# A change to a kernel

A Trainium2 kernel in Tile. Each change is traced through the code before it is run; then its result is given, and at the end why.

## The inputs

The reference program's inputs, by name, type and shape:

~~~text
L0_attn_x: float32 [4, 512, 512]
L0_attn_Wq: float32 [512, 512]
L0_attn_bq: float32 [512]
L0_attn_Wk: float32 [512, 512]
L0_attn_bk: float32 [512]
L0_attn_Wv: float32 [512, 512]
L0_attn_bv: float32 [512]
L0_attn_Wo: float32 [512, 512]
L0_attn_bo: float32 [512]
L0_ffn_gate_cp: float32 [8134]
L0_ffn_up_cp: float32 [8134]
L0_ffn_down_cp: float32 [8134]
~~~

## The kernel

This version passes the check below. Parts that the changes do not touch are left out, as marked.

~~~python
import math
from collections import deque
from contextlib import ExitStack
import numpy as np
import concourse.bass as bass
import concourse.tile as tile
from concourse import mybir
from concourse.masks import make_identity
from concourse._compat import with_exitstack
F32 = mybir.dt.float32
I32 = mybir.dt.int32
AF = mybir.ActivationFunctionType
ALU = mybir.AluOpType
PSUM = bass.MemoryType.PSUM
P = 128
B, S, D, H = 4, 512, 512, 16
HD = D // H
INTER = 2048
EPS = 1e-5
NB = D // P
NTT = B * NB
NG = 4
NHG = H // NG
NEG = -3.0e38
LAG = 3
BIG = 3.4e38
SLOPES = [2.0 ** (-8.0 / H * (h + 1)) for h in range(H)]
NSAMP = INTER * D
NCTRL = max(16, int(NSAMP / 128.9))
GRID = np.linspace(0.0, NCTRL - 1.0, NSAMP, dtype=np.float64)
SEG = np.clip(np.floor(GRID).astype(np.int64), 0, NCTRL - 2)
NCG = 8
NCD = 20
# ... lines 34 to 40 stand in the diff
def control_parts(rows, cols, nc):
    seg = SEG.reshape(rows, cols)
    f = GRID.reshape(rows, cols) - seg
    f2, f3 = f * f, f * f * f
    h = (
        0.5 * (-f + 2.0 * f2 - f3),
        0.5 * (2.0 - 5.0 * f2 + 3.0 * f3),
        0.5 * (f + 4.0 * f2 - 3.0 * f3),
        0.5 * (f3 - f2),
    )
    rel = seg - seg[:, :1]
    assert rel.min() >= 0 and rel.max() + 4 <= nc
    phi = np.zeros((rows, nc, cols))
    rr, cc = np.meshgrid(np.arange(rows), np.arange(cols), indexing="ij")
    for k in range(4):
        phi[rr, rel + k, cc] = h[k]
    points = np.clip(seg[:, :1] - 1 + np.arange(nc)[None, :], 0, NCTRL - 1)
    return phi, rel, points
def first_knots(rows, cols):
    start = GRID.reshape(rows, cols)[:, 0]
    return (np.floor(start) + 1.0 - start) / (GRID[1] - GRID[0])
def pieces(rel, knot, rows):
    late = (np.ptp(knot[rows]) > 64.0) & (knot[rows] < 64.0)
    return rel[rows] - late[:, None]
def mixed(piece):
    return np.nonzero(piece.max(axis=0) != piece.min(axis=0))[0]
def cubics(samples):
    s = np.asarray(samples, np.float64)
    half = max(0.5 * np.ptp(s), 1.0)
    v = np.vander((s - s.mean()) / half, min(4, len(s)), increasing=True)
    return np.linalg.qr(v)[0]
def runs(samples):
    s = np.sort(np.asarray(samples, np.int64))
    return np.split(s, np.nonzero(np.diff(s) != 1)[0] + 1) if len(s) else []
def matched(options, room):
    owner = {}
    def place(i, seen):
        for slot in ((r, k) for r in options[i] for k in range(room[r])):
            if slot not in seen:
                seen.add(slot)
                if slot not in owner or place(owner[slot], seen):
                    owner[slot] = i
                    return True
        return False
    for i in range(len(options)):
        place(i, set())
    got = np.full(len(options), -1)
    for (r, _), i in owner.items():
        got[i] = r
# ... lines 90 to 125 stand in the diff
    phi, rel, points = control_parts(INTER, D, NCG)
    knot = first_knots(INTER, D)
    piece = [pieces(rel, knot, order[g]) for g in range(NRT)]
    coef = np.zeros((NRT, P, NCG, 2 * Q32))
    stretch = np.zeros((P, len(LINKS), NRT * 4))
    for g in range(NRT):
        mix = mixed(piece[g])
        mine = phi[order[g]]
        at = {}
        for w in range(NW4):
            for e in range(NW):
                at[window(g, w) + e] = w // 2 * Q32 + w % 2 * NW + e
        assert all(s in at for s in mix)
        for s in mix:
            coef[g, :, :, at[s]] = mine[:, :, s]
        for r in runs(np.setdiff1d(np.arange(D), mix)):
            assert not np.diff(piece[g][0, r]).any()
            n = sum(window(g, w) + NW // 2 < r[0] for w in range(NW4))
            basis = cubics(r)
            whole = np.zeros((D, 4))
            whole[r, : basis.shape[1]] = basis
            for k in range(basis.shape[1]):
                part, row = divmod(k * NST + n, 2 * NST)
                coef[g, :, :, part * Q32 + 2 * NW + row] = mine[:, :, r] @ basis[:, k]
            for x, (s, q) in enumerate(LINKS):
                if s == n:
                    stretch[:, x, 4 * g : 4 * g + 4] = whole[q * P : (q + 1) * P]
# ... lines 153 to 203 stand in the diff
        s[(h % NG) * HD : (h % NG + 1) * HD, h // NG] = 1.0 / math.sqrt(HD) / SLOPES[h]
# ... lines 205 to 229 stand in the diff
        if ins.engine == mybir.EngineType.SP:
            continue
        if ins.engine in last:
            tc.add_manual_dep(
                ins,
                last[ins.engine],
                mybir.DependencyInfo(mybir.DependencyClass.NoSync, mybir.DependencyReason.DATA),
                reason="in order",
            )
        last[ins.engine] = ins.name
@with_exitstack
def block_kernel(
    ctx: ExitStack,
    tc: tile.TileContext,
    xT: bass.AP,
    cols: bass.AP,
    Wo: bass.AP,
    xp: bass.AP,
    Wqp: bass.AP,
    Wkp: bass.AP,
    Wvp: bass.AP,
    rowpts: bass.AP,
    downpts: bass.AP,
# ... lines 253 to 259 stand in the diff
    nc = tc.nc
    xpf = xp.rearrange("b s d -> (b s) d")
    keep = ctx.enter_context(tc.tile_pool(name="keep", bufs=1))
    dram = ctx.enter_context(tc.tile_pool(name="dram", bufs=1, space=bass.MemoryType.DRAM))
    mid = [dram.tile([P, S], F32, name=f"mid{j}") for j in range(NTT)]
    xnT = {}
    samples = [dram.tile([D + Q32, S], F32, name=f"samples{b}") for b in range(B)]
# ... lines 267 to 274 stand in the diff
    stretcht = keep.tile([P, len(LINKS), NRT * 4], F32, name="stretcht")
    ident = keep.tile([P, P], F32, name="ident")
    make_identity(nc, ident)
    wp = ctx.enter_context(tc.tile_pool(name="woset", bufs=1))
    xpp = ctx.enter_context(tc.tile_pool(name="xp", bufs=1))
    ctp = ctx.enter_context(tc.tile_pool(name="ctxT", bufs=1))
    xtp = ctx.enter_context(tc.tile_pool(name="xt", bufs=3))
    wsb = {}
    def load_w(name, w, pool):
        wsb[name] = pool.tile([P, NB, D], F32, name=f"w{name}")
        nc.sync.dma_start(out=wsb[name], in_=w.rearrange("(c p) d -> p c d", p=P))
    bcol = wp.tile([P, 5, NHG], F32, name="bcol")
# ... lines 287 to 294 stand in the diff
        def load():
            xt.append(xtp.tile([P, S], F32, name="xt"))
            nc.sync.dma_start(out=xt[0], in_=xT[b, r * P : (r + 1) * P, :])
        def go():
            ps = pool.tile([P, S], F32, name=tag)
            for c in range(NB):
                nc.tensor.matmul(
                    ps,
                    lhsT=wsb["o"][:, c, r * P : (r + 1) * P],
                    rhs=ctxT[b][:, c, :],
                    start=(c == 0),
                    stop=(c == NB - 1),
                )
            nc.vector.scalar_tensor_tensor(
                xt[0], ps, bocol[:, r : r + 1], xt[0], ALU.add, ALU.add
            )
            nc.sync.dma_start(out=mid[b * NB + r], in_=xt[0])
# ... lines 312 to 314 left out
    def stretch_moments(b):
        banks = [ps_m.tile([P, S], F32, name="mm") for _ in range(3)]
        place = {0: (0, 0), 2: (0, 1), 1: (1, 0), 3: (1, 1), 4: (2, 0)}
        seen = set()
        for x, (s, q) in enumerate(LINKS):
            k, half = place[s]
# ... lines 321 to 328 left out
        rows = moments[b].rearrange("(m s) d -> s m d", s=NST)
        for k, ps in enumerate(banks):
# ... lines 331 to 339 left out
    def load_feat(b):
        for j in range(NB):
            for w in range(NW4):
# ... lines 343 to 345 left out
                if at[1] - at[0] != Q32:
                    lo = 1
                if at[3] - at[2] != Q32:
                    hi = NB - 1
                for q in [*range(lo), *range(hi, NB)]:
                    nc.sync.dma_start(out=to[:, q], in_=samples[b][at[q] : at[q] + NW])
                rows = samples[b][at[lo] : at[lo] + (hi - lo) * Q32]
# ... lines 353 to 355 left out
            rows = moments[b].rearrange("(q r) d -> r q d", q=NB)
# ... lines 357 to 361 left out
    with ExitStack() as att:
        spl = att.enter_context(tc.tile_pool(name="spl", bufs=2))
        attw = att.enter_context(tc.tile_pool(name="attw", bufs=1))
        qkp = att.enter_context(tc.tile_pool(name="qk", bufs=2))
        vp = att.enter_context(tc.tile_pool(name="v", bufs=2))
        sp = att.enter_context(tc.tile_pool(name="soft", bufs=1))
        tp = att.enter_context(tc.tile_pool(name="turn", bufs=1))
        stat = att.enter_context(tc.tile_pool(name="stat", bufs=4))
        ps_s = att.enter_context(tc.tile_pool(name="ps_s", bufs=NG, space=PSUM))
        ps_c = att.enter_context(tc.tile_pool(name="ps_c", bufs=1, space=PSUM))
        ps_m = att.enter_context(tc.tile_pool(name="ps_m", bufs=3, space=PSUM))
        xpt = {}
        def load_x(b):
            xpt[b] = xpp.tile([P, NB, D], F32, name="xp")
# ... lines 376 to 383 stand in the diff
        load_w("q", Wqp, attw)
        load_w("k", Wkp, attw)
        nc.sync.dma_start(out=gpt, in_=rowpts)
# ... lines 387 to 393 stand in the diff
            base=1 - S,
            channel_multiplier=0,
            allow_small_or_imprecise_dtypes=True,
        )
        nc.gpsimd.affine_select(
            out=dist[:, S - P :],
            in_=dist[:, S - P :],
            pattern=[[-1, P]],
            compare_op=ALU.is_ge,
            fill=NEG,
            base=0,
# ... lines 405 to 418 stand in the diff
                def go():
                    tabs[c] = shaped(spare[c % 3])
                    nc.sync.dma_start(out=tabs[c], in_=coef[c])
                return go
            def term(c, w):
                tmp = w2[:, w] if c == 0 else shaped(temps[w])
                def times():
                    g = gpt[:, w, :, c : c + 1].to_broadcast([P, NRT, 2 * Q32])
                    nc.vector.tensor_tensor(tmp, tabs[c], g, ALU.mult)
                def plus():
                    nc.vector.tensor_tensor(w2[:, w], w2[:, w], tmp, ALU.add)
                return [times, plus] if c else [times]
            def turn_rows(q):
                def go():
                    ps = ps_m.tile([P, 4, P], F32, name="mm")
                    for w in range(2):
                        for part in range(2):
                            for k in range(NB):
                                nc.tensor.matmul(
                                    ps[k * Q32 : (k + 1) * Q32, 2 * w + part, :],
                                    lhsT=w2[:, w, NB * q + k, part * Q32 : (part + 1) * Q32],
                                    rhs=ident,
                                    start=True,
                                    stop=True,
                                )
                    nc.scalar.copy(wT[:, q], ps)
                return go
            steps = [(0.0, load(0)), (0.0, load(1))]
            for c in range(NCG):
                if c + 2 < NCG:
                    steps.append((0.0, load(c + 2)))
# ... lines 450 to 457 stand in the diff
            tabs = {}
            def clear():
                nc.gpsimd.memset(wd, 0.0)
            def load(r, c):
                def go():
                    lo, hi = int(offsets[c]), int(offsets[c + PER])
                    tabs[r, c] = spl.tile([P, widest], F32, name="tab")
                    nc.sync.dma_start(out=tabs[r, c][:, : hi - lo], in_=downtab[r, :, lo:hi])
                return go
            def term(r, c):
# ... lines 468 to 537 stand in the diff
        def stat_steps(b):
            r = rstd[:, b * NB : (b + 1) * NB]
            def moments_of(t):
                st = stat.tile([P, 6], F32, name="st")
                nc.vector.bn_stats(st, xpt[b][:, t])
                nc.vector.bn_aggr(mean[:, b * NB + t], st)
            def guess():
                variance[b] = var = stat.tile([P, NB], F32, name="var")
                nc.vector.tensor_scalar_add(var, mean[:, b * NB : (b + 1) * NB, 1], EPS)
# ... lines 547 to 576 left out
            def go():
                j = b * NB + t
                xn = tp.tile([P, D], F32, name="xn", bufs=2)
                ready[b, t] = xn
                nc.vector.tensor_scalar(
                    xn,
                    xpt[b][:, t],
                    mean[:, j, 0:1],
                    rstd[:, j : j + 1],
                    ALU.subtract,
                    ALU.mult,
                )
# ... lines 589 to 591 left out
                    xnT[b] = xtp.tile([P, NB, S], F32, name="xnT", bufs=2)
                ps = ps_m.tile([P, NB, P], F32, name="mm")
# ... lines 594 to 599 left out
            def go():
                ps = ps_m.tile([P, S], F32, name="mm")
                for c in range(NB):
                    nc.tensor.matmul(
                        ps,
                        lhsT=wsb[name][:, c, hg * P : (hg + 1) * P],
                        rhs=xnT[b][:, c, :],
                        start=(c == 0),
                        stop=(c == NB - 1),
                    )
                o = qkp.tile([P, S], F32, name=f"{name}T")
                g = slice(hg, hg + 1)
                if name == "q":
                    nc.scalar.activation(o, ps, AF.Identity, bias=bqs[:, g], scale=qs[:, g])
                else:
                    nc.scalar.activation(o, ps, AF.Identity, bias=bcol[:, 1, g])
                qk[b, hg, name] = o
            return go
        def value(b, t):
            def go():
                if t == 0:
                    vals[b] = vp.tile([P, NB, D], F32, name="v")
                ps = ps_m.tile([P, D], F32, name="mm")
                for c in range(NB):
                    nc.tensor.matmul(
                        ps,
                        lhsT=xnT[b][:, c, t * P : (t + 1) * P],
                        rhs=wsb["v"][:, c, :],
                        start=(c == 0),
                        stop=(c == NB - 1),
                    )
                nc.vector.tensor_copy(vals[b][:, t, :], ps)
# ... lines 632 to 653 left out
            total = stat.tile([P, NG], F32, name="sum")
# ... lines 655 to 692 left out
            ps = ps_m.tile([P, NG, P], F32, name="mm")
# ... lines 694 to 700 left out
        def values(b, hg):
            ps = ps_c.tile([P, S], F32, name="c")
            for c in range(NB):
                w = pT.pop((b, hg, c))
                for j in range(NG):
                    nc.tensor.matmul(
                        ps[j * HD : (j + 1) * HD, c * P :],
                        lhsT=vals[b][:, c, hg * P + j * HD : hg * P + (j + 1) * HD],
                        rhs=w[:, j, :],
                        start=(c == 0),
                        stop=(c == NB - 1),
# ... lines 712 to 719 stand in the diff
                nc.scalar.activation(
                    ctxT[b][:, hg], ps, AF.Identity, bias=bcol[:, 2, hg : hg + 1]
                )
            return keep_it
        items = {n: [] for n in range(len(units) + LAG)}
        small = {n: [] for n in range(len(units) + LAG)}
        early = {n: [] for n in range(len(units) + LAG)}
        def project_out(b, spots):
            for r, n in enumerate(spots):
                load, go = proj(b, r, ps_m, "mm")
                items[n - 2].append(load)
                (early if n % NB == NB - 1 else items)[n].append(go)
        for b in range(B):
            at = 4 * NHG * b
# ... lines 734 to 765 left out
        warm = ps_m.tile([P, NB, P], F32, name="mm")
        for k in range(16):
            nc.tensor.matmul(warm[:, k % NB, :], lhsT=ident, rhs=ident, start=True, stop=True)
        one, two = first_stats(0), first_stats(2)
        for step in (*one[:3], two[0], one[3]):
# ... lines 771 to 775 left out
        for step in two[1:]:
# ... lines 777 to 794 left out
        for n in range(len(units) + LAG):
# ... lines 796 to 821 left out
            for step in items[n]:
                step()
            for c in turns[2:]:
                turn(old, c)
            for step in small[n]:
                step()
            some_weights(0.5 * budget)
            if old:
                soft.pop(old)
# ... lines 831 to 840 stand in the diff
    def product(b, q, w, pool, tag):
        ps = [pool.tile([P, S], F32, name=tag) for _ in range(NB)]
        for part in range(2):
            for k in range(NB):
                rows = slice(k * Q32, (k + 1) * Q32)
                nc.tensor.matmul(
                    ps[k],
                    lhsT=wT[rows, q, 2 * w + part, :],
                    rhs=feat[b][rows, part, q, :],
                    start=(part == 0),
# ... lines 851 to 858 stand in the diff
            nc.scalar.activation(acts[k], ps, AF.Silu)
    def up(b, q, pool=ps_g, tag="g"):
# ... lines 861 to 879 stand in the diff
                own[b] = [ps_o.tile([P, S], F32, name="o") for _ in range(NB)]
            for r in range(NB):
                for half in range(2):
                    rows = slice(r * Q32, (r + 1) * Q32)
                    nc.tensor.matmul(
                        own[b][r][half * ND : (half + 1) * ND, :],
                        lhsT=basist[rows, g + half, :],
                        rhs=inner[b, g + half][rows, :],
                        start=(g == 0),
# ... lines 889 to 935 stand in the diff
    last = [proj(B - 1, r, ps_o, "o") for r in range(NB)]
    for load, _ in last[:3]:
# ... lines 938 to 947 stand in the diff
            kind, which = step[0], step[1:]
            tiles = range(*map(int, which.split(":"))) if ":" in which else None
            if kind == "G":
                gate(b, int(which))
            elif kind == "U":
                up(b, int(which))
            elif kind == "V":
                up(b, int(which), ps_o, "o")
            elif kind == "P":
                last[int(which)][1]()
                if int(which) == 0:
                    last[3][0]()
            elif kind == "M":
                inner_moments(b, tiles)
            elif kind == "m":
                inner_moments(b - 1, tiles)
# ... lines 964 to 969 stand in the diff
                down_values(b - 1, tiles, ps_g, "g")
            else:
                down_moments(b - 1)
    for b, steps in enumerate(plans):
        carry_out(b, steps)
def kernel(**inputs):
    import concourse.bacc as _bacc
    from concourse.bass_utils import run_bass_kernel_spmd as _run
    given = {}
    x = np.asarray(inputs["L0_attn_x"])
    given["xp"] = x
    given["xT"] = np.ascontiguousarray(x[:, :, HORDER].transpose(0, 2, 1))
    given["Wo"] = np.ascontiguousarray(np.asarray(inputs["L0_attn_Wo"])[:, HORDER])
    by_columns = lambda a: np.asarray(a).reshape(NHG, P).T
    biases = [by_columns(inputs[f"L0_attn_b{k}"]) for k in "qkv"]
    biases.append(by_columns(np.asarray(inputs["L0_attn_bo"])[HORDER]))
    given["cols"] = np.ascontiguousarray(np.stack(biases + [QSCALE], axis=1).astype(np.float32))
    for k in "qkv":
        given[f"W{k}p"] = np.asarray(inputs[f"L0_attn_W{k}"])
    gate, up, down = (np.asarray(inputs[f"L0_ffn_{k}_cp"]) for k in ("gate", "up", "down"))
    rows = np.stack([gate[ROW_POINTS], up[ROW_POINTS]])
# ... lines 991 to 1002 stand in the diff
        args.append(
            nc.dram_tensor(
                f"in_{name}_dram", a.shape, mybir.dt.from_np(a.dtype), kind="ExternalInput"
            ).ap()
        )
    args.append(nc.dram_tensor("out_dram", (B, D, S), F32, kind="ExternalOutput").ap())
# ... lines 1009 to 1013 left out
~~~

## The check

Each version is built for the chip and then run in the instruction-level simulator with its race detector on. The run must end, and the outputs must be finite and agree with the reference within bounds. A version can fail by a data race, a semaphore race, a deadlock, NaN or inf, wrong values, a read of memory that it has not written, or a refusal by the build. The simulator fills memory that was never written with NaN and refuses most reads of bytes that still belong to an earlier tile. Tile gives a tile its slot at its first write; tiles of one tag take their slots in the order in which the code first writes them, while other ready work may be reordered; a deadlock over slots is found when the kernel is built.

## Change 1, to the kernel above

~~~diff
--- before.py
+++ after.py
@@ -34,7 +34,8 @@
 NRT = INTER // P
 Q32 = 32
 ND = 64
-NI = 4
+NE = 8
+NX = 9 + 4
 NW, NW4 = 11, 4
 NST = NW4 + 1
 LINKS = [(0, 0), (2, 1), (1, 0), (2, 2), (1, 1), (3, 2), (4, 3), (3, 3)]
@@ -90,36 +91,60 @@
     return got
 def down_groups(rel):
     knot = first_knots(D, INTER)
-    order = np.argsort(knot, kind="stable")
-    for shift in range(D):
-        groups = np.roll(order, -shift).reshape(NB, P)
-        quarter = np.full(INTER, -1)
-        for r in range(NB):
-            m = mixed(pieces(rel, knot, groups[r]))
-            if (quarter[m] >= 0).any():
-                break
-            quarter[m] = r
-        room = [INTER // NB - int((quarter == r).sum()) for r in range(NB)]
-        free = np.nonzero(quarter < 0)[0]
-        if len(free) != sum(room) or min(room) < 0:
-            continue
-        beside = [set(quarter[max(s - 1, 0) : s + 2].tolist()) - {-1} for s in free]
-        got = matched([sorted(o) for o in beside], room)
-        alone = free[got < 0]
-        lack = [r for r in range(NB) if (got == r).sum() < room[r]]
-        if len(alone) == NI and len(lack) == 1:
-            quarter[free] = np.where(got < 0, lack[0], got)
-            parts = [runs(np.setdiff1d(np.nonzero(quarter == r)[0], alone)) for r in range(NB)]
-            if all(4 * len(p) <= ND for p in parts):
-                return groups, quarter, alone
-    raise AssertionError("no such groups")
-def row_order(quarter):
-    knot = first_knots(INTER, D)
-    order = np.zeros((NRT, NB, Q32), np.int64)
-    for r in range(NB):
-        i = np.nonzero(quarter == r)[0]
-        order[:, r] = i[np.argsort(knot[i], kind="stable")].reshape(NRT, Q32)
-    return np.sort(order, axis=2).reshape(NRT, P)
+    groups = np.argsort(knot, kind="stable").reshape(NE, D // NE)
+    eighth = np.full(INTER, -1)
+    for e in range(NE):
+        m = mixed(pieces(rel, knot, groups[e]))
+        assert (eighth[m] < 0).all()
+        eighth[m] = e
+    near = [set(eighth[max(s - 1, 0) : s + 2].tolist()) - {-1} for s in range(INTER)]
+    near = [[int(e)] if e >= 0 else sorted(n) for e, n in zip(eighth, near)]
+    return groups, near
+def row_order(near):
+    knot, step = first_knots(INTER, D), 1.0 / (GRID[1] - GRID[0])
+    at = [np.ceil(k + step * np.arange(NW4 + 1)) for k in knot]
+    fits = lambda i, g: all(
+        any(window(g, w) <= c <= window(g, w) + NW for w in range(NW4)) for c in at[i] if c < D
+    )
+    tiles = [[g for g in range(NRT) if fits(i, g)] for i in range(INTER)]
+    half = Q32 // 2
+    made = {(g, e): [] for g in range(NRT) for e in range(NE)}
+    places = {}
+    def place(new, eighths):
+        came, queue = {}, deque([new])
+        while queue:
+            i = queue.popleft()
+            for way in ((g, e) for g in tiles[i] for e in eighths.get(i, near[i])):
+                if way in came:
+                    continue
+                came[way] = i
+                if len(made[way]) < half:
+                    while True:
+                        i = came[way]
+                        old = places.get(i)
+                        places[i] = way
+                        made[way].append(i)
+                        if i == new:
+                            return True
+                        made[old].remove(i)
+                        way = old
+                queue.extend(made[way])
+        return False
+    alone = [i for i in range(INTER) if not place(i, {})]
+    any_of = lambda rows: {j: range(NE) for j in rows}
+    for i in alone:
+        assert place(i, any_of(alone)) or place(i, any_of(range(INTER)))
+    eighth = np.array([places[i][1] for i in range(INTER)])
+    alone = np.array([i for i in range(INTER) if eighth[i] not in near[i]])
+    made = np.array([[made[g, e] for e in range(NE)] for g in range(NRT)])
+    made = np.sort(made, axis=2)
+    lower = made.reshape(NRT // 2, 2, NE, half)[:, :, NE - 1 : NB - 1 : -1]
+    upper = made.reshape(NRT // 2, 2, NE, half)[:, :, :NB]
+    made = np.stack([lower, upper], axis=4)
+    made[:, 1] = made[:, 1, ..., ::-1]
+    kept = made.copy()
+    kept[:, 0, ..., 1], kept[:, 1, ..., 1] = made[:, 1, ..., 1], made[:, 0, ..., 1]
+    return made.reshape(NRT, P), kept.reshape(NRT, P), eighth, alone
 def window(g, w):
     return min(max(8 * g + 129 * w - 1, 0), D - NW)
 def row_tables(order):
@@ -153,51 +178,81 @@
                     whole[q * P : (q + 1) * P] = 0.0
             assert not whole.any()
     return coef, stretch, points[order]
-def down_tables(groups, quarter, alone, order):
+def down_tables(groups, eighth, alone, order):
     phi, rel, points = control_parts(D, INTER, NCD)
+    seg = SEG.reshape(D, INTER)[:, :1]
     knot = first_knots(D, INTER)
-    tile_of = np.zeros(INTER, np.int64)
-    row_of = np.zeros(INTER, np.int64)
-    for g in range(NRT):
-        tile_of[order[g]] = g
-        row_of[order[g]] = np.arange(P)
+    middle = np.array([0.5 * (knot[g].min() + knot[g].max()) for g in groups])[eighth]
+    period = np.rint((np.arange(INTER) - middle) * (GRID[1] - GRID[0])).astype(np.int64)
+    period = np.clip(period, 0, ND // 4 - 1)
+    for e in range(NE):
+        fits = rel[groups[e]] == period + (eighth > e)
+        fits[:, eighth == e] = True
+        fits[:, alone] = True
+        assert fits.all()
+    grid = GRID.reshape(D, INTER)
+    place = {int(s): (f, p) for f in range(NRT) for p, s in enumerate(order[f])}
+    cubic = [cubics(np.nonzero(period == j)[0]) for j in range(ND // 4)]
+    column = np.arange(ND).reshape(2, ND // 4, 2)
     basis = np.zeros((P, NRT, ND))
-    moments = np.zeros((D, NCD, NB, ND))
-    single_parts = np.zeros((D, NI, NCD))
-    for r in range(NB):
-        o = 0
-        for run in runs(np.setdiff1d(np.nonzero(quarter == r)[0], alone)):
-            c = cubics(run)
-            for other in range(NB):
-                if other != r:
-                    g = groups[other]
-                    assert not np.diff(pieces(rel, knot, g)[:, run], axis=1).any()
-                    moments[g, :, r, o : o + c.shape[1]] = phi[g][:, :, run] @ c
-            basis[row_of[run], tile_of[run], o : o + c.shape[1]] = c
-            o += c.shape[1]
-        assert o <= ND
-    for r in range(NB):
-        if r != quarter[alone[0]]:
-            single_parts[groups[r]] = phi[groups[r]][:, :, alone].transpose(0, 2, 1)
-    parts, ranges = [], []
+    for j in range(ND // 4):
+        for s, c in zip(np.nonzero(period == j)[0], cubic[j]):
+            if s not in alone:
+                f, p = place[int(s)]
+                basis[p, f, column[:, j]] = c.reshape(2, 2)
+    chains = []
+    for i in sorted(alone.tolist(), key=lambda i: (place[i][0], place[i][1] % 2, place[i][1])):
+        f, p = place[i]
+        if chains and place[chains[-1][-1]] == (f, p - 2):
+            chains[-1].append(i)
+        else:
+            chains.append([i])
+    chains.sort(key=np.mean)
+    spot, homes, left = {}, [], len(alone)
+    for chain in chains:
+        first = max(int(chain[0] * Q32 / INTER), max(spot.values(), default=-1) + 1)
+        first = min(first, Q32 - left)
+        left -= len(chain)
+        homes.append((*place[chain[0]], len(chain), first))
+        spot.update((i, first + n) for n, i in enumerate(chain))
+    parts = np.zeros((D, NCD, NX, Q32))
+    for e, g in enumerate(groups):
+        r, half = (e, 1) if e < NB else (NE - 1 - e, 0)
+        for a in range(NRT // 2):
+            mine = order[2 * a + half, r * Q32 : (r + 1) * Q32]
+            parts[g, :, a] = phi[g][:, :, mine]
+        for s, k in spot.items():
+            if eighth[s] != e:
+                parts[g, :, NRT // 2, k] = phi[g][:, :, s]
+        for j in range(ND // 4):
+            at = np.nonzero(period == j)[0]
+            for side, there in enumerate(((eighth > e) & (period == j), (eighth < e) & (period == j))):
+                there[alone] = False
+                if not there.any():
+                    continue
+                piece = j + 1 - side
+                f = grid[g][:, at] - (seg[g] + piece)
+                f2, f3 = f * f, f * f * f
+                for k, h in enumerate(
+                    (
+                        0.5 * (-f + 2.0 * f2 - f3),
+                        0.5 * (2.0 - 5.0 * f2 + 3.0 * f3),
+                        0.5 * (f + 4.0 * f2 - 3.0 * f3),
+                        0.5 * (f3 - f2),
+                    )
+                ):
+                    both = parts[g, piece + k, 9 + 2 * side : 11 + 2 * side]
+                    both[:, :, 2 * j : 2 * j + 2] = (h @ cubic[j]).reshape(-1, 2, 2)
+                    parts[g, piece + k, 9 + 2 * side : 11 + 2 * side] = both
+    rows = np.stack([np.concatenate([groups[NE - 1 - r], groups[r]]) for r in range(NB)])
+    table, ranges = [], []
     for c in range(NCD):
-        values = np.stack(
-            [
-                phi[groups[r], c][:, order[:, r * Q32 : (r + 1) * Q32].reshape(-1)]
-                for r in range(NB)
-            ]
-        ).reshape(NB, P, NRT, Q32)
-        mom = moments[groups.reshape(-1), c].reshape(NB, P, NB, ND)
-        both = []
-        for a in (values, mom):
-            hit = np.nonzero(a.any(axis=(0, 1, 2)))[0]
-            lo, hi = int(hit[0]), int(hit[-1]) + 1
-            both.append((lo, hi))
-            parts.append(a[:, :, :, lo:hi].reshape(NB, P, -1))
-        ranges.append(both)
-    singles = single_parts[groups].transpose(1, 0, 2, 3)
-    at = [(int(tile_of[s]), int(row_of[s])) for s in alone]
-    return basis, np.concatenate(parts, axis=2), ranges, points[groups], singles, at
+        a = parts[rows, c]
+        hit = np.nonzero(a.any(axis=(0, 1, 2)))[0]
+        lo, hi = int(hit[0]), int(hit[-1]) + 1
+        ranges.append((lo, hi))
+        table.append(a[..., lo:hi].reshape(NB, P, -1))
+    return basis, np.concatenate(table, axis=2), ranges, points[rows], rows, homes
 def query_scales():
     s = np.zeros((P, NHG), np.float32)
     for h in range(H):
@@ -205,25 +260,16 @@
     return s
 def single(a):
     return np.ascontiguousarray(a.astype(np.float32))
-GROUPS, _quarter, _alone = down_groups(control_parts(D, INTER, NCD)[1])
-APART = int(_quarter[_alone[0]])
-HORDER = GROUPS.reshape(-1)
-ORDER = row_order(_quarter)
+_groups, _near = down_groups(control_parts(D, INTER, NCD)[1])
+ORDER, KEPT, _eighth, _alone = row_order(_near)
 _coef, _stretch, ROW_POINTS = row_tables(ORDER)
-_basis, _down, DOWN_RANGES, DOWN_POINTS, _singles, ALONE = down_tables(
-    GROUPS, _quarter, _alone, ORDER
+_basis, _down, DOWN_RANGES, DOWN_POINTS, _rows, ALONE = down_tables(
+    _groups, _eighth, _alone, KEPT
 )
+HORDER = _rows.reshape(-1)
 COEF = single(_coef.transpose(2, 1, 0, 3))
 STRETCH, BASIS, DOWN = single(_stretch), single(_basis), single(_down)
-SINGLES = single(_singles)
 QSCALE = query_scales()
-def moment_rows(k, r):
-    if k == 0:
-        pair = 2 - r // 2 * 2
-        return [(pair, 0), (pair + 1, ND)]
-    if r == APART:
-        return [(r ^ 1, (r ^ 1) % 2 * ND)]
-    return [(r ^ 1, 0), (-1, ND)]
 def in_order(tc):
     last = {}
     for ins in list(tc.nc.cur_bb.bb.instructions):
@@ -253,7 +299,6 @@
     coef: bass.AP,
     stretch: bass.AP,
     basis: bass.AP,
-    singles: bass.AP,
     downtab: bass.AP,
     out: bass.AP,
 ):
@@ -267,8 +312,12 @@
     moments = [dram.tile([NRT * 4 * NST, S], F32, name=f"moments{b}") for b in range(B)]
     feat = {0: keep.tile([P, 2, NB, S], F32, name="feat")}
     wT = keep.tile([P, NB, 4, P], F32, name="wT")
-    dR = keep.tile([P, NRT, P], F32, name="dR")
-    dM = keep.tile([P, 2, NB, P], F32, name="dM")
+    dRM = keep.tile([P, NRT * P], F32, name="dRM")
+    NR = (NRT // 2 + 1) * P
+    dR = dRM[:, :NR].rearrange("p (a n) -> p a n", n=P)
+    dM = dRM[:, NR : NR + NB * P].rearrange("p (r n) -> p r n", n=P)
+    edge = [keep.tile([P, S], F32, name=f"edge{k}") for k in range(2)]
+    lone = [keep.tile([P, S], F32, name=f"lone{k}") for k in range(2)]
     basist = keep.tile([P, NRT, ND], F32, name="basist")
     gpt = keep.tile([P, 2, NRT, NCG], F32, name="gpt")
     dpt = keep.tile([P, NB, NCD], F32, name="dpt")
@@ -287,8 +336,8 @@
     bocol, qs = bcol[:, 3], bcol[:, 4]
     bqs = wp.tile([P, NHG], F32, name="bqs")
     dist = wp.tile([P, S], F32, name="dist")
-    NC = NRT * Q32 + NB * ND
-    wd = wp.tile([P, NB, NC], F32, name="wd")
+    wd = wp.tile([P, NB * S], F32, name="wd")
+    wdr = wd[:, : NB * NX * Q32].rearrange("p (r t x) -> p r t x", r=NB, x=Q32)
     ctxT = {}
     def proj(b, r, pool, tag):
         xt = []
@@ -376,8 +425,9 @@
             for t in range(NB):
                 r = (b * NB + t) * P
                 nc.sync.dma_start(out=xpt[b][:, t], in_=xpf[r : r + P, :])
-        singlet = attw.tile([P, NB, NI, NCD], F32, name="singlet")
-        wsingle = attw.tile([P, NB, NI], F32, name="wsingle")
+        for k in range(2):
+            nc.gpsimd.memset(lone[k], 0.0)
+            nc.gpsimd.memset(edge[k], 0.0)
         load_x(0)
         load_w("v", Wvp, attw)
         nc.sync.dma_start(out=bcol, in_=cols)
@@ -387,7 +437,6 @@
         nc.sync.dma_start(out=dpt, in_=downpts)
         nc.sync.dma_start(out=stretcht, in_=stretch)
         nc.sync.dma_start(out=basist, in_=basis)
-        nc.sync.dma_start(out=singlet, in_=singles)
         nc.gpsimd.iota(
             dist,
             pattern=[[1, S]],
@@ -405,14 +454,13 @@
             channel_multiplier=1,
         )
         def row_weight_steps():
-            w2 = dR.rearrange("p (w a) (t x) -> p w (a t) x", w=2, x=2 * Q32)
-            room = wd.rearrange("p r n -> p (r n)")
+            w2 = dRM.rearrange("p (w t x) -> p w t x", w=2, x=2 * Q32)
             size = NRT * 2 * Q32
             spare = [
                 feat[0].rearrange("p h c s -> p (h c s)")[:, k * size : (k + 1) * size]
                 for k in range(3)
             ]
-            temps = [room[:, :size], room[:, size : 2 * size]]
+            temps = [wd[:, :size], wd[:, size : 2 * size]]
             shaped = lambda a: a.rearrange("p (t x) -> p t x", x=2 * Q32)
             tabs = {}
             def load(c):
@@ -450,8 +498,7 @@
                 for w in range(2):
                     steps += [(1.2, half) for half in term(c, w)]
             return steps, [(1.0, turn_rows(q)) for q in range(NB)]
-        sizes = [(NRT * (y[1] - y[0]), NB * (m[1] - m[0])) for y, m in DOWN_RANGES]
-        offsets = np.cumsum([0] + [v + m for v, m in sizes])
+        offsets = np.cumsum([0] + [NX * (hi - lo) for lo, hi in DOWN_RANGES])
         PER = 2
         widest = int(max(offsets[c + PER] - offsets[c] for c in range(0, NCD, PER)))
         def down_steps():
@@ -468,70 +515,45 @@
                 def go():
                     tab = tabs[r, c - c % PER]
                     at = int(offsets[c] - offsets[c - c % PER])
-                    for part, n in enumerate(sizes[c]):
-                        lo, hi = DOWN_RANGES[c][part]
-                        cut = slice(0, NRT * Q32) if part == 0 else slice(NRT * Q32, NC)
-                        groups = NRT if part == 0 else NB
-                        w = wd[:, r, cut].rearrange("p (t x) -> p t x", t=groups)[:, :, lo:hi]
-                        nc.vector.scalar_tensor_tensor(
-                            w,
-                            tab[:, at : at + n].rearrange("p (t x) -> p t x", t=groups),
-                            dpt[:, r, c : c + 1],
-                            w,
-                            ALU.mult,
-                            ALU.add,
-                        )
-                        at += n
+                    lo, hi = DOWN_RANGES[c]
+                    w = wdr[:, r, :, lo:hi]
+                    nc.vector.scalar_tensor_tensor(
+                        w,
+                        tab[:, at : at + NX * (hi - lo)].rearrange("p (t x) -> p t x", t=NX),
+                        dpt[:, r, c : c + 1],
+                        w,
+                        ALU.mult,
+                        ALU.add,
+                    )
                 return go
-            def turn_values(q):
+            def turn_values(pairs):
                 def go():
                     ps = ps_m.tile([P, NB, P], F32, name="mm")
-                    for k in range(NB):
-                        g = NB * q + k
+                    for k, a in enumerate(pairs):
                         for r in range(NB):
                             nc.tensor.matmul(
                                 ps[r * Q32 : (r + 1) * Q32, k, :],
-                                lhsT=wd[:, r, g * Q32 : (g + 1) * Q32],
+                                lhsT=wdr[:, r, a],
                                 rhs=ident,
                                 start=True,
                                 stop=True,
                             )
-                    nc.scalar.copy(dR[:, NB * q : NB * (q + 1)], ps)
+                    nc.scalar.copy(dR[:, pairs[0] : pairs[-1] + 1], ps[:, : len(pairs)])
                 return go
-            def single_terms():
-                cp = dpt.rearrange("p r (o c) -> p r o c", o=1).to_broadcast([P, NB, NI, NCD])
-                nc.vector.tensor_tensor(singlet, singlet, cp, ALU.mult)
-                nc.vector.tensor_reduce(
-                    wsingle, singlet, axis=mybir.AxisListType.X, op=ALU.add
-                )
-            def turn_moments(k):
-                def go():
-                    ps = ps_m.tile([P, NB, P], F32, name="mm")
-                    for r in range(NB):
-                        m = wd[:, r, NRT * Q32 :].rearrange("p (t x) -> p t x", x=ND)
-                        for src, lo in moment_rows(k, r):
-                            w = wsingle[:, r, :] if src < 0 else m[:, src, :]
-                            nc.tensor.matmul(
-                                ps[lo : lo + w.shape[1], r, :],
-                                lhsT=w,
-                                rhs=ident,
-                                start=True,
-                                stop=True,
-                            )
-                    for r in range(NB):
-                        for src, lo in moment_rows(k, r):
-                            rows = slice(lo, lo + (NI if src < 0 else ND))
-                            nc.scalar.copy(dM[rows, k, r], ps[rows, r])
-                return go
+            def turn_moments():
+                ps = ps_m.tile([P, NB, P], F32, name="mm")
+                for r in range(NB):
+                    m = wdr[:, r, NRT // 2 + 1 :].rearrange("p t x -> p (t x)")
+                    nc.tensor.matmul(ps[:, r, :], lhsT=m, rhs=ident, start=True, stop=True)
+                nc.scalar.copy(dM, ps)
             loads = [(r, c) for r in range(NB) for c in range(0, NCD, PER)]
             steps = [(0.0, clear), (0.0, load(*loads[0])), (0.0, load(*loads[1]))]
             for n, (r, c0) in enumerate(loads):
-                steps += [(0.7, term(r, c)) for c in range(c0, c0 + PER)]
+                steps += [(0.6, term(r, c)) for c in range(c0, c0 + PER)]
                 if n + 2 < len(loads):
                     steps.append((0.0, load(*loads[n + 2])))
-            steps.append((0.8, single_terms))
-            steps += [(1.0, turn_values(q)) for q in range(NB)]
-            return steps + [(1.0, turn_moments(k)) for k in range(2)]
+            steps += [(1.0, turn_values(range(a, min(a + NB, 9)))) for a in range(0, 9, NB)]
+            return steps + [(1.0, turn_moments)]
         mean = wp.tile([P, NTT, 2], F32, name="mean")
         rstd = wp.tile([P, NTT], F32, name="rstd")
         variance, ready = {}, {}
@@ -712,8 +734,7 @@
                     )
             if hg == 0:
                 if b == B - 1:
-                    room = wd.rearrange("p r n -> p (r n)")[:, : NB * S]
-                    ctxT[b] = room.rearrange("p (c s) -> p c s", c=NB)
+                    ctxT[b] = wd.rearrange("p (c s) -> p c s", c=NB)
                 else:
                     ctxT[b] = ctp.tile([P, NB, S], F32, name="ctxT")
             def keep_it():
@@ -831,10 +852,9 @@
         assert not weights
         values(B - 1, NHG - 1)()
     featp = ctx.enter_context(tc.tile_pool(name="feat", bufs=1))
-    dzp = ctx.enter_context(tc.tile_pool(name="dz", bufs=1))
-    dxp = ctx.enter_context(tc.tile_pool(name="dx", bufs=2))
     midp = ctx.enter_context(tc.tile_pool(name="midp", bufs=NB))
     actp = ctx.enter_context(tc.tile_pool(name="actp", bufs=NB + 1))
+    madep = ctx.enter_context(tc.tile_pool(name="made", bufs=NB))
     intp = ctx.enter_context(tc.tile_pool(name="intp", bufs=6 * NB))
     ps_g = ctx.enter_context(tc.tile_pool(name="ps_g", bufs=NB, space=PSUM))
     ps_o = ctx.enter_context(tc.tile_pool(name="ps_o", bufs=NB, space=PSUM))
@@ -851,8 +871,8 @@
                     stop=(part == 1),
                 )
         return ps
-    acts, inner, own, sums, res, dz, beside = {}, {}, {}, {}, {}, {}, {}
-    spot = [r for r in range(NB) if r != APART].index
+    around = {}
+    acts, inner, made, own, sums, res = {}, {}, {}, {}, {}, {}
     def gate(b, q):
         for k, ps in enumerate(product(b, q, 0, ps_g, "g")):
             acts[k] = actp.tile([P, S], F32, name="act")
@@ -861,19 +881,22 @@
         for k, ps in enumerate(product(b, q, 1, pool, tag)):
             o = intp.tile([P, S], F32, name="inner")
             nc.vector.tensor_tensor(o, ps, acts.pop(k), ALU.mult)
-            inner[b, NB * q + k] = o
-            for j, (g, p) in enumerate(ALONE):
-                if g == NB * q + k:
-                    nc.sync.dma_start(
-                        out=apart(b)[ND + j : ND + j + 1],
-                        in_=o[p : p + 1].rearrange("p (o s) -> p o s", o=1).to_broadcast(
-                            [1, NB - 1, S]
-                        ),
-                    )
-    def apart(b):
-        if b not in beside:
-            beside[b] = dxp.tile([ND + NI, NB - 1, S], F32, name="dx")
-        return beside[b]
+            g = NB * q + k
+            inner[b, g] = o
+            made[g] = madep.tile([P, S], F32, name="made")
+            nc.gpsimd.tensor_copy(made[g], o)
+            if g % 2:
+                for to, come in ((inner[b, g - 1], made[g]), (o, made[g - 1])):
+                    nc.sync.dma_start(out=odd_rows(to), in_=odd_rows(come))
+                for f, p, n, at in ALONE:
+                    if f // 2 == g // 2:
+                        keep_alone(b, inner[b, f], p, n, at)
+    def odd_rows(t):
+        return t.rearrange("(p o) s -> o p s", o=2)[1]
+    def keep_alone(b, t, p, n, at):
+        rows = t.rearrange("(p o) s -> o p s", o=2)[p % 2, p // 2 : p // 2 + n]
+        for r in range(NB):
+            nc.sync.dma_start(out=lone[b % 2][r * Q32 + at : r * Q32 + at + n], in_=rows)
     def inner_moments(b, tiles):
         for g in tiles[::2]:
             if g == 0:
@@ -889,47 +912,56 @@
                         stop=(g == NRT - 2),
                     )
         if tiles[-1] == NRT - 1:
-            ps = own.pop(b)
-            dz[b] = [dzp.tile([P, S], F32, name=f"dz{k}") for k in range(2)]
-            dx = apart(b)
-            halves = [dz[b][r // 2][r % 2 * ND : (r % 2 + 1) * ND] for r in range(NB)]
-            for half, bank in zip(halves, ps):
-                nc.scalar.copy(half, bank[ND:])
-            for half, bank in zip(halves, ps):
-                nc.vector.tensor_tensor(half, bank[:ND], half, ALU.add)
-            for r, half in enumerate(halves):
-                if r ^ 1 != APART:
-                    nc.scalar.copy(dx[:ND, spot(r ^ 1)], half)
+            t, turned = [xtp.tile([P, NB, S], F32, name="xnT", bufs=2) for _ in range(2)]
+            total = [xpp.tile([P, NB, D], F32, name="xp"), ctp.tile([P, NB, S], F32, name="ctxT")]
+            u = [edge[0], *(total[k // NB][:, k % NB] for k in range(NE - 2)), edge[1]]
+            for k, bank in enumerate(own.pop(b)):
+                if k == 0:
+                    nc.vector.tensor_copy(u[NE - 2][:ND], bank[:ND])
+                    nc.vector.tensor_copy(u[1][ND:], bank[ND:])
+                else:
+                    nc.scalar.copy(t[:, k], bank)
+                    nc.sync.dma_start(out=turned[:ND, k], in_=t[ND:, k])
+                    nc.sync.dma_start(out=turned[ND:, k], in_=t[:ND, k])
+            parts = [t[:, k] for k in range(1, NB)] + [turned[:, k] for k in range(NB - 1, 0, -1)]
+            around[b] = u, deque(enumerate(parts, 2))
+    def add_moments(b, n):
+        u, steps = around[b]
+        for k, part in [steps.popleft() for _ in range(min(n, len(steps)))]:
+            e = NE - 1 - k
+            nc.vector.tensor_tensor(u[e][:ND], u[e + 1][:ND], part[:ND], ALU.add)
+            nc.gpsimd.tensor_tensor(u[k][ND:], u[k - 1][ND:], part[ND:], ALU.add)
     def down_values(b, tiles, pool, tag):
-        for g in tiles:
-            if g == 0:
-                sums[b] = [pool.tile([P, S], F32, name=tag) for _ in range(NB)]
-                for r in range(NB):
-                    res[b, r] = midp.tile([P, S], F32, name="res")
-                    nc.sync.dma_start(out=res[b, r], in_=mid[b * NB + r])
-            o = inner[b, g]
+        if tiles[0] == 0:
+            sums[b] = [pool.tile([P, S], F32, name=tag) for _ in range(NB)]
+            for r in range(NB):
+                res[b, r] = midp.tile([P, S], F32, name="res")
+                nc.sync.dma_start(out=res[b, r], in_=mid[b * NB + r])
+        steps = [(g // 2, [inner[b, g], inner[b, g + 1]]) for g in tiles[::2]]
+        if tiles[-1] == NRT - 1:
+            steps.append((NRT // 2, 2 * [lone[b % 2]]))
+        for a, values in steps:
             for r in range(NB):
                 rows = slice(r * Q32, (r + 1) * Q32)
+                for half, o in enumerate(values):
+                    cols = slice(half * ND, (half + 1) * ND)
+                    nc.tensor.matmul(
+                        sums[b][r][cols, :],
+                        lhsT=dR[rows, a, cols],
+                        rhs=o[rows, :],
+                        start=(a == 0),
+                        stop=False,
+                    )
+    def down_moments(b):
+        add_moments(b, NE)
+        u = around.pop(b)[0]
+        for r in range(NB):
+            for half, e in ((0, NE - 1 - r), (1, r)):
+                cols = slice(half * ND, (half + 1) * ND)
                 nc.tensor.matmul(
-                    sums[b][r],
-                    lhsT=dR[rows, g, :],
-                    rhs=o[rows, :],
-                    start=(g == 0),
-                    stop=False,
+                    sums[b][r][cols, :], lhsT=dM[:, r, cols], rhs=u[e], start=False, stop=True
                 )
-    def down_moments(b):
-        dx = beside.pop(b)
         for r in range(NB):
-            nc.tensor.matmul(
-                sums[b][r], lhsT=dM[:, 0, r], rhs=dz[b][1 - r // 2], start=False, stop=False
-            )
-            if r == APART:
-                rows = slice((r ^ 1) % 2 * ND, ((r ^ 1) % 2 + 1) * ND)
-                rhs = dz[b][r // 2][rows]
-            else:
-                rows = slice(0, ND + NI)
-                rhs = dx[:, spot(r)]
-            nc.tensor.matmul(sums[b][r], lhsT=dM[rows, 1, r], rhs=rhs, start=False, stop=True)
             o = res.pop((b, r))
             nc.vector.tensor_tensor(o, sums[b][r], o, ALU.add)
             nc.sync.dma_start(out=out[b, r * P : (r + 1) * P, :], in_=o)
@@ -938,10 +970,10 @@
         load()
     plans = [
         "F G0 P0 U0 P1 G1 P2 U1 P3 G2 V2 G3 V3",
-        "F G0 m0:8 U0 m8:16 G1 R0:6 U1 R6:12 G2 R12:16 U2 S G3 V3",
-        "F G0 m0:8 U0 m8:16 G1 R0:6 U1 R6:12 G2 R12:16 U2 S G3 V3",
-        "G0 m0:8 U0 m8:16 G1 R0:6 U1 R6:12 G2 R12:16 U2 S G3 V3",
-        "E0:12 m0:16 E12:16 S",
+        "F G0 m0:8 U0 m8:16 G1 T R0:6 U1 T R6:12 G2 R12:16 U2 S G3 V3",
+        "F G0 m0:8 U0 m8:16 G1 T R0:6 U1 T R6:12 G2 R12:16 U2 S G3 V3",
+        "G0 m0:8 U0 m8:16 G1 T R0:6 U1 T R6:12 G2 R12:16 U2 S G3 V3",
+        "E0:12 m0:16 T E12:16 S",
     ]
     def carry_out(b, steps):
         for step in steps.split():
@@ -964,6 +996,8 @@
             elif kind == "F":
                 feat[b + 1] = (keep if b % 2 else featp).tile([P, 2, NB, S], F32, name="feat")
                 load_feat(b + 1)
+            elif kind == "T":
+                add_moments(b - 1, 3)
             elif kind == "R":
                 down_values(b - 1, tiles, ps_o, "o")
             elif kind == "E":
@@ -991,12 +1025,11 @@
     given["rowpts"] = np.ascontiguousarray(rows.transpose(2, 0, 1, 3))
     given["downpts"] = np.ascontiguousarray(down[DOWN_POINTS].transpose(1, 0, 2))
     given["coef"], given["stretch"], given["basis"] = COEF, STRETCH, BASIS
-    given["singles"] = SINGLES
     given["downtab"] = DOWN
     nc = _bacc.Bacc("TRN2", target_bir_lowering=False, num_devices=1)
     arrays, args = {}, []
     for name in (
-        "xT cols Wo xp Wqp Wkp Wvp rowpts downpts coef stretch basis singles downtab"
+        "xT cols Wo xp Wqp Wkp Wvp rowpts downpts coef stretch basis downtab"
     ).split():
         a = given[name]
         arrays[f"in_{name}_dram"] = a
~~~

### Trace

1. Hunks in order.
 - Constants: `NI` goes; `NE = 8` and `NX = 13` arrive.
 - Host tables: groups become 8 by 64. `row_order` returns `ORDER` and `KEPT`. `down_tables` is rebuilt, and `SINGLES`, `APART`, `moment_rows` go.
 - `keep`: `dR` and `dM` become views of `dRM`; `edge[2]` and `lone[2]` are added.
 - `wd` shrinks to [128, 2048] with view `wdr`; gpsimd memsets of `lone` and `edge` are added.
 - Weight steps: `w2`, `temps`, `term`, `turn_values` and `turn_moments` change.
 - FFN: pool `made` (4 slots) replaces `dz`/`dx`. `up` adds gpsimd copies and partition-strided DMAs. `inner_moments` reuses tags `xnT`, `xp`, `ctxT`; `add_moments` is new; `down_values` and `down_moments` issue 64-column matmuls.
 - Plans gain `T`; the `singles` argument goes.

2. Host order. `made` is (8, 2, 4, 16, 2) after the stack. At row r*32+2k+o, o=0 holds eighth 7-r and o=1 holds eighth r; `made[:, 1] = made[:, 1, ..., ::-1]` flips the odd tile. `kept` exchanges the o=1 entries of the two tiles. The even tile's odd rows then come from the odd tile's o=1, which is eighth 7-r, so the even tile's block r is all 7-r and the odd tile's block is all r. The capacity 16*8*16 = 2048 equals `INTER`. The asserts over `place` and `fits` depend on data too long to run by hand; no printed line contradicts them.

3. Does the device make the same exchange? In `up`, `made[g]` is a full copy of `o` taken before the exchange. At odd g, `(inner[b, g - 1], made[g]), (o, made[g - 1])` moves odd rows both ways from copies, so neither direction reads exchanged data. First trip q=0, k=1: made[0] and made[1] both exist; last, q=3, k=3: made[14] and made[15]. The DMA that overwrites odd rows of `o` must follow the gpsimd read of `o`; both are tile accesses, which Tile orders by semaphore. Four `made` slots cover two pairs. The result matches `KEPT`.

4. Is the strided SBUF access addressed correctly? `t.rearrange("(p o) s -> o p s", o=2)[1]` leaves dims [2 rows, 64], [1, 512], with the offset at partition 1. The Trainium skill's DMA page says that the DGE takes the partition from dim 0 only and that later steps stay inside the row. Here the partition step is in dim 0 once `o` is indexed away, and only DMAs use it. The rule that dim 0 must step exactly one row is stated for compute engines. `keep_alone` uses the same form with n rows from p//2, matching `p - 2` chaining.

5. Lone rows. A chain's row `at` goes to `lone[b % 2][r * Q32 + at ...]` for each r; unused rows are zero from the gpsimd memset. The weights sit in slot `NRT // 2` for every e except the home eighth, whose own-tile weight covers that sample; `basis` skips `alone`. The second use of the same buffer is two blocks later, after `down_values(b)`, and the write after read is tracked.

6. Weights. `w2` needs 2*16*64 = 2048, exactly `dRM`; `temps` needs 2*1024, exactly `wd`. `wdr` needs 4*13*32 = 1664 of 2048. `NR` = 1152, plus 512 is 1664. `turn_values` runs a=0..3, 4..7, then 8 alone; the last copies `ps[:, :1]` into `dR[:, 8:9]`, so the unwritten part of the bank is not read. `turn_moments` writes all of `ps[:, r, :]`, M=128, before the copy to `dM`. `clear` zeroes `wd`, so columns outside every range are not NaN. `dRM` is overwritten after `turn_rows` has read `w2`; same tile, so ordered.

7. Table indices. The highest period j is 15, so `piece` reaches 16 and `piece + k` reaches 19, inside `NCD` = 20. `parts[g, piece + k, 9 + 2 * side : 11 + 2 * side]` is (64, 2, 32), and the reshape to (-1, 2, 2) fits `2 * j : 2 * j + 2`. Basis column 32*h + 2*j + l equals row (t, x) of the flattened `m`. Side 0 lands in rows 0..63, side 1 in 64..127.

8. Is every piece of `u` written before it is read? `u` is edge[0], six slices, edge[1]. Bank 0 gives u[6][:64] (eighth 7) and u[1][64:] (eighth 0). For k=2, e=5: u[5][:64] = u[6] + t[:,1] (eighth 6), and u[2][64:] = u[1] + eighth 1. For k=5: `turned[:, 3]` supplies eighth 3 below and eighth 4 above. For k=7: u[0][:64] adds eighth 1, and u[7][64:] adds eighth 6. The remaining halves, u[0][64:] and u[7][:64], are the memset zeros and are never rewritten. Thus u[e][:64] sums eighths above e and u[e][64:] those below, agreeing with step 7. `t[:, 0]` and `turned[:, 0]` are never read.

9. Engine rules. `nc.gpsimd.tensor_tensor` and `nc.gpsimd.tensor_copy` take SBUF only; PSUM banks are read by vector and scalar. The vector adds start both SBUF inputs at partition 0, so the quadrant hang does not arise. Each gpsimd chain stays on partitions 64..127, each lane on its own partitions, and Tile adds waits.

10. Matmuls into `sums`. `lhsT=dR[rows, a, cols]` has K=32, M=64, output at 0 or 64; `inner_moments` already prints that shape. By the Trainium skill's PSUM page, `first_mm` clears the bank only on the written quadrants, so the two halves' starts at a=0 clear quadrants 0-1 and 2-3 separately. Every bank r takes only row block r. `down_moments` then adds with K=128, `start=False`, both halves once; the a=0 matmuls set the bits for all 512 columns. Half 0 pairs dM columns of group 7-r with u[7-r], as `rows` says.

11. Slots. `T` follows `m8:16` (plan 4: `m0:16`), so `around[b-1]` exists, and 3+3 drains all six; `add_moments(b, NE)` empties any rest. Tags `xp`, `ctxT`, `xnT` are reused by b+1 only after `down_moments(b)` in code order. The last ctxT of attention lives in `wd`, so `proj(B - 1)` is not disturbed. `inner`: 16 old + 8 new = 24 by U1; R0:6 and R6:12 stand before U2. `made` slots release on their DMAs, which wait on no `made` tile beyond their own pair.

12. Space. Persistent pools: keep about 48 KiB, woset 18.3, xp 8, ctxT 8, the xt pool 26. The FFN adds feat 16, midp 8, actp 10, made 8, intp 48. Total about 198 KiB, under about 208. In attention, +4 in keep and -4 for `wd` cancel, and `singlet` goes. The exact `widest` depends on table values.

13. No fault follows from the printed lines. The riskiest new access is the partition-strided exchange, closed by `t.rearrange("(p o) s -> o p s", o=2)[1]` putting the step in dim 0 and by the copies in `made`. Remaining doubt is in host asserts and how the builder takes that view. The forecast is a pass.

Verdict before the run: it passes the check (chance of passing: 80 in 100).

### Result

The version passed the check.

## Why change 1 passed

A near version failed with a data race:

~~~text
PsumBankConflict: PSUM bank conflict (core 0): PE WRITE(o_4747) and the earlier PE WRITE(o_4747) both use PSUM bank 7, partitions 0-31, and nothing orders them: the earlier instruction is PE instruction #1875 and engine PE is only synchronized with PE instructions through #1872. PSUM collision: two Tensor Engine matmuls from different row tiles (stationary operands at SBUF partitions 64 and 0, tiling mode 64x64) write the same PSUM bank quadrant (partitions 0-63 and 0-63) without ordering. The PE array runs different row tiles of one tiling mode concurrently; on trn2 this is NRT error 1004 (PSUM_COLLISION) at 4 or more fp32 columns per matmul and silently wrong sums at 1-2 columns.
[cut]
~~~

From that version to this one (the hunks that bear on the fault; 2 others are left out):

~~~diff
--- before.py
+++ after.py
@@ -317,4 +317,5 @@
     dR = dRM[:, :NR].rearrange("p (a n) -> p a n", n=P)
     dM = dRM[:, NR : NR + NB * P].rearrange("p (r n) -> p r n", n=P)
+    edge = [keep.tile([P, S], F32, name=f"edge{k}") for k in range(2)]
     lone = [keep.tile([P, S], F32, name=f"lone{k}") for k in range(2)]
     basist = keep.tile([P, NRT, ND], F32, name="basist")
@@ -427,4 +428,5 @@
         for k in range(2):
             nc.gpsimd.memset(lone[k], 0.0)
+            nc.gpsimd.memset(edge[k], 0.0)
         load_x(0)
         load_w("v", Wvp, attw)
@@ -913,17 +915,21 @@
             t, turned = [xtp.tile([P, NB, S], F32, name="xnT", bufs=2) for _ in range(2)]
             total = [xpp.tile([P, NB, D], F32, name="xp"), ctp.tile([P, NB, S], F32, name="ctxT")]
+            u = [edge[0], *(total[k // NB][:, k % NB] for k in range(NE - 2)), edge[1]]
             for k, bank in enumerate(own.pop(b)):
-                nc.scalar.copy(t[:, k], bank)
-                if k:
+                if k == 0:
+                    nc.vector.tensor_copy(u[NE - 2][:ND], bank[:ND])
+                    nc.vector.tensor_copy(u[1][ND:], bank[ND:])
+                else:
+                    nc.scalar.copy(t[:, k], bank)
                     nc.sync.dma_start(out=turned[:ND, k], in_=t[ND:, k])
                     nc.sync.dma_start(out=turned[ND:, k], in_=t[:ND, k])
-            dz[b] = {1: t[:, 0]}
             parts = [t[:, k] for k in range(1, NB)] + [turned[:, k] for k in range(NB - 1, 0, -1)]
-            to = [total[k // NB][:, k % NB] for k in range(NE - 2)]
-            sums_of[b] = deque(zip(range(2, NE), parts, to))
+            around[b] = u, deque(enumerate(parts, 2))
     def add_moments(b, n):
-        for k, part, to in [sums_of[b].popleft() for _ in range(min(n, len(sums_of[b])))]:
-            nc.gpsimd.tensor_tensor(to, dz[b][k - 1], part, ALU.add)
-            dz[b][k] = to
+        u, steps = around[b]
+        for k, part in [steps.popleft() for _ in range(min(n, len(steps)))]:
+            e = NE - 1 - k
+            nc.vector.tensor_tensor(u[e][:ND], u[e + 1][:ND], part[:ND], ALU.add)
+            nc.gpsimd.tensor_tensor(u[k][ND:], u[k - 1][ND:], part[ND:], ALU.add)
     def down_values(b, tiles, pool, tag):
         if tiles[0] == 0:
@@ -949,31 +955,11 @@
     def down_moments(b):
         add_moments(b, NE)
-        wrote = {}
-        for k in range(NB):
-            behind, before = NB - 1 - k, (1 - k) % NB
-            for r, rows in ((behind, slice(0, ND)), (before, slice(ND, P))):
-                earlier = wrote.pop(r, None)
-                for half, e in ((0, NE - 1 - r), (1, r)):
-                    of = e if r == before else NE - 1 - e
-                    if of == 0:
-                        continue
-                    cols = slice(half * ND, (half + 1) * ND)
-                    mm = nc.tensor.matmul(
-                        sums[b][r][cols, :],
-                        lhsT=dM[rows, r, cols],
-                        rhs=dz[b][of][rows],
-                        start=False,
-                        stop=earlier is not None,
-                    )
-                    if earlier is not None:
-                        tc.add_manual_dep(
-                            mm.ins,
-                            earlier,
-                            mybir.DependencyInfo(
-                                mybir.DependencyClass.Sync, mybir.DependencyReason.DATA
-                            ),
-                            reason="one bank",
-                        )
-                wrote[r] = mm.ins.name
+        u = around.pop(b)[0]
+        for r in range(NB):
+            for half, e in ((0, NE - 1 - r), (1, r)):
+                cols = slice(half * ND, (half + 1) * ND)
+                nc.tensor.matmul(
+                    sums[b][r][cols, :], lhsT=dM[:, r, cols], rhs=u[e], start=False, stop=True
+                )
         for r in range(NB):
             o = res.pop((b, r))
~~~

The place where the near version broke was the last accumulation into `sums[b][r]`, where sums over the eighths above and below both enter one bank. This version stacks them on partitions 0-63 and 64-127 of one `u[e]` and issues `lhsT=dM[:, r, cols], rhs=u[e]`: contraction over all 128 partitions, so no second row tile. The two calls per bank write partitions 0-63 and 64-127, different quadrants. The memset of `edge` supplies the zeros that `u[0][ND:]` and `u[7][:ND]` need at full height.

The near version contracted `dM[rows, r, cols]` with `rows` 0-63 for one part and 64-127 for the other, both into `sums[b][r][cols, :]`. The message describes this: operands at partitions 64 and 0, mode 64x64, bank 7, both outputs on partitions 0-63. The likely pair is the two `half` 0 calls for one `r`. Its `add_manual_dep` did not give an order the checker accepts: PE was synchronized only through #1872, the earlier write being #1875. Why is not printed.

The rule comes from the message and the Trainium skill's PSUM page, which agree: different row tiles of one tiling mode may not write one bank quadrant at once, and software must order them. A chip run of either version: not run.

The trace in hindsight. The forecast was right. Step 10 decided it, with "then adds with K=128" and "Every bank r takes only row block r", but the only hazard it checked by name was the accumulate bits; it did not name the collision of two row tiles in one bank. Step 8 supplies the other half: its zeros and sums make the 128-row operand valid. Step 13 named the strided exchange as riskiest, while the near run failed at the moment matmuls. The counts 2048, 1664, 1152, piece limit 19, 24 inner tiles and about 198 KiB all recount. Step 2 left the host asserts to data, and step 12 left `widest`; the pass settles both, and the strided view in the build and simulator only.

To carry over. When matmuls accumulate into one PSUM bank, list the start partition and height of each stationary operand per output quadrant: two row tiles of one tiling mode there need a proven order, while stacking the parts into one 128-partition operand, with unused halves zeroed, removes the second tile.
